# A change to a kernel

A Trainium2 kernel in raw Bass. Each change is traced through the code before it is run; then its result is given, and at the end why.

## The inputs

From the reference program:

~~~python
kernel_name = 'mk_cond_seq_d2_seqx_r4_830f2a'
~~~

The reference program's inputs, by name, type and shape:

~~~text
x: float32 [8, 512, 256]
cond_256: float32 [8, 64]
L0_cond_attn_gamma_w: float32 [256, 64]
L0_cond_attn_beta_w: float32 [256, 64]
L0_cond_W_q: float32 [256, 256]
L0_cond_W_k: float32 [256, 256]
L0_cond_W_v: float32 [256, 256]
L0_cond_W_o: float32 [256, 256]
L0_cond_attn_alpha_w: float32 [256, 64]
L0_cond_ffn_gamma_w: float32 [256, 64]
L0_cond_ffn_beta_w: float32 [256, 64]
L0_cond_gate_w: float32 [1024, 256]
L0_cond_hidden_w: float32 [1024, 256]
L0_cond_out_w: float32 [256, 1024]
L0_cond_out_b: float32 [256]
L0_cond_ffn_alpha_w: float32 [256, 64]
L1_cond_norm_w: float32 [256, 64]
L1_cond_up_w: float32 [2048, 256]
L1_cond_down_w: float32 [256, 1024]
~~~

## The kernel

This version passes the check below. Parts that the changes do not touch are left out, as marked.

~~~python
from contextlib import ExitStack
import concourse.bass as bass
from concourse import mybir
F32 = mybir.dt.float32
F32R = mybir.dt.float32r
F16 = mybir.dt.float16
BF16 = mybir.dt.bfloat16
ALU = mybir.AluOpType
ACT = mybir.ActivationFunctionType
AX_X = mybir.AxisListType.X
P = 128
EPS = 1e-6
QUANT_EPS = 1e-5
ROUND = 12582912.0
P_SHIFT = 6.931471805599453
def build(nc, x, cond, w, out):
    B, S, D = x.shape
    C = cond.shape[1]
    F = w["gate_w"].shape[0]
    H = 16
    DH = D // H
    SCALE = (H / D) ** 0.5
    KD = D // P
    KF = F // P
    TT = S // P
    HT = P // DH
    NPART = 3
    KROWS = 6 * DH
    VW = NPART * DH + 1
    Q_PARTS = (0, 1, 2, 0, 1, 0)
    K_PARTS = (0, 0, 0, 1, 1, 2)
    NCH = 2 * KF
    HALF = S // 2
    STEPS = 2 * H
# ... lines 35 to 41 left out
    T_OT = T_PV + STEPS + 1
    T_OP = (T_OT + 3, T_OT + 4)
    T_SQ2, T_XN2, T_XT2, T_H2, T_HH2, T_HL2 = [T_OT + n for n in (5, 7, 8, 9, 10, 11)]
    T_GH = [T_OT + 13 + n * 15 // 16 for n in range(NCH)]
# ... lines 46 to 48 left out
    NP_BUF = 4
# ... lines 50 to 53 left out
    NSC = 5
    with ExitStack() as ctx:
        def sb(name, shape, dt=F32):
            return ctx.enter_context(nc.sbuf_tensor(name, shape, dt))
# ... lines 58 to 65 left out
        x2_d = nc.dram_tensor("x2_d", (B, S, D), F32).ap()
# ... lines 67 to 70 left out
        wup = wgh
        ident = sb("ident", [P, P], F32)
        ident_bf = sb("ident_bf", [P, P], BF16)
        ones = sb("ones", [P, P], F32)
        half_pow = sb("half_pow", [P, TT], F32)
# ... lines 76 to 82 left out
        table = sb("table", [P, NSC * KD, B])
        cur = sb("cur", [P, 2, NSC * KD])
        wabs = sb("wabs", [P, 1])
        wmean = sb("wmean", [P, 1])
        winv = sb("winv", [P, 1])
        wdeq = sb("wdeq", [P, 1])
        xa = sb("xa", [P, TT, D])
        xr = sb("xr", [P, TT, D])
        x1 = sb("x1", [P, TT, D])
# ... lines 92 to 94 left out
        xn = sb("xn", [P, TT, D])
        stat = sb("stat", [P, 2, 3, TT])
        h32 = sb("h32", [P, KD, S])
        hp = [sb(f"hp{i}", [P, KD, S], F32R) for i in range(2)]
        hs = [sb(f"hs{i}", [P, KD, S], F32R) for i in range(2)]
# ... lines 100 to 108 left out
        pl = sb("pl", [P, NP_BUF, 2 * S], F16)
        osum = sb("osum", [P, 2 * TT, DH])
        orec = sb("orec", [P, 2 * TT])
        o = sb("o", [P, TT, D])
        oT = hs
# ... lines 114 to 116 left out
        xn_flat = xn[:, :, :].rearrange("p t d -> p (t d)")
        rest = xt + [xn_flat[:, 0:S], xn_flat[:, S:2 * S]]
        a32 = sb("a32", [P, 2, HALF])
        a2 = [sb(f"a2{i}", [P, 2, HALF], F32R) for i in range(2)]
        wdown = vst[:, :, :, :].rearrange("p t h w -> p (t h w)")[:, 0:KF * D].rearrange("p (k n) -> p k n", n=D)
        ge = p32
        hb = [qst[:, 4 * i:4 * i + 4, :].bitcast(F32).rearrange("p a b -> p (a b)") for i in range(2)]
# ... lines 124 to 130 stand in the diff
        raw_out = stage_q[:, 4 * KD * D:4 * KD * D + KD * F].rearrange("p (n i) -> p n i", i=F)
        raw_gh = stage_k.rearrange("p (n i) -> p n i", i=D)
        raw_up = stage_q.rearrange("p (n i) -> p n i", i=D)
        raw_down = stage_k[:, 0:KD * F]
        tern_t = stage_k[:, KD * F:2 * KD * F]
        tern = tern_t.bitcast(BF16)[:, 0:KD * F]
        core = ps("core", [P, 4, 512])
        smb = [core[:, n, :] for n in range(2)]
        stb = [core[:, 2 + n, :] for n in range(2)]
# ... lines 140 to 146 stand in the diff
        names = """past raw_load raw_up_load raw_down_load cond_load ob_load ident_set consts_set cond_t cond_tc cw_t cw_tc
        tab_mm tab_copy row_mm row_copy row_ob alpha_stored kones
        wt_t wt_hi wt_lo cur_set cur2_set
        xa_load xr_load al_load sq1 ms1 rs1 xn1 xt1 h32_1 hh1 hl1
        qk_mm qk_h qk_r qk_m qk_l v_mm v_h v_r v_m v_l parts0_st parts1_st v_st stack0_ld stack1_ld v0_ld v1_ld
        smax_mm smax shift_t shift_c shift_st shift_ld
        st_mm exp_ ph_ pl_pool pl_dve pv_mm o_sum o_rec o_norm
# ... lines 154 to 160 stand in the diff
            v = b * per + k
            if isinstance(v, int) and (v <= 0 or b >= B):
                return
            eng.wait_ge(s[name], v)
        def past(eng, b):
            if not isinstance(b, int):
                eng.sem_inc(s["past"], 1)
        def need_low(eng, b, m):
            n = sum(k <= m % STEPS for k in ON_DVE)
            if m % STEPS in ON_DVE:
                need(eng, "pl_dve", N_DVE, b + m // STEPS, n)
            else:
                need(eng, "pl_pool", N_POOL, b + m // STEPS, m % STEPS + 1 - n)
        def run_pipeline(eng, iteration):
            for i in (-1, 0, 1):
                iteration(i, i >= 1, i >= 0, True)
            with eng.Fori(2, B - 1) as i:
                iteration(i, True, True, True)
            for i in (B - 1, B):
                iteration(i, True, i < B, False)
        def timeline(i, prev, here, prep):
            there = (prep, here, prev)
            def at(z, t):
                return [i + 1 - t // STEPS] if t % STEPS == z and there[t // STEPS] else []
            def stream(z, t0):
# ... lines 186 to 191 stand in the diff
                     [t[:, :, :].rearrange("p k n -> p (k n)")[:, 512 * g:512 * g + 512] for t in dst])
                    for g in range(len(tiles) // 4)]
        def cols(raw):
            return lambda r, k: raw[:, r, k * P:(k + 1) * P]
        WG = (groups(cols(raw_qkvo), 3 * KD, KD, wqkv)
              + groups(cols(raw_qkvo[:, 3 * KD:4 * KD, :]), KD, KD, wo)
              + groups(cols(raw_gh), 2 * KF, KD, wgh)
              + groups(cols(raw_out), KD, KF, wout))
        WG_UP = groups(cols(raw_up), 2 * KF, KD, wup)
        block = ctx.enter_context(nc.Block())
        def rows_of(t, b):
            return t[bass.ds(b, 1), :, :].rearrange("o (t p) d -> p (o t) d", p=P)
        @block.sync
        def _(sp):
            def need_sp(name, per, b, k):
                need(sp, name, per, b, k)
                past(sp, b)
            sp.dma_start(condr[:, :], cond).then_inc(s["cond_load"], 16)
            for i, n in enumerate(KINDS):
                sp.dma_start(cw[:, i, :, :], w[n].rearrange("(k p) c -> p k c", p=P)).then_inc(s["cond_load"], 16)
            sp.dma_start(obrow[:, :], w["out_b"].rearrange("(o d) -> o d", o=1).broadcast_to([B, D])).then_inc(s["ob_load"], 16)
            for i, n in enumerate(("W_q", "W_k", "W_v", "W_o")):
                sp.dma_start(raw_qkvo[:, KD * i:KD * i + KD, :], w[n].rearrange("(r p) i -> p r i", p=P)).then_inc(s["raw_load"], 16)
            for i, n in enumerate(("gate_w", "hidden_w")):
                sp.dma_start(raw_gh[:, KF * i:KF * i + KF, :], w[n].rearrange("(r p) i -> p r i", p=P)).then_inc(s["raw_load"], 16)
            sp.dma_start(raw_out, w["out_w"].rearrange("(r p) i -> p r i", p=P)).then_inc(s["raw_load"], 16)
            sp.wait_ge(s["row_ob"], 1)
            sp.dma_start(alpha_d, arow[:, :]).then_inc(s["alpha_stored"], 16)
            sp.wait_ge(s["alpha_stored"], 16)
            def stack(b, tile):
                for n in range(2):
                    need_sp(f"parts{n}_st", 16 * KD, b, 16 * (tile + 1))
                need_sp("st_mm", 2 * STEPS, b - 1, HT * 4 * (tile + 1))
                for st, which, parts in ((qst, 0, Q_PARTS), (kst, 1, K_PARTS)):
                    for g, part in enumerate(parts):
                        sp.dma_start(st[g * DH:(g + 1) * DH, tile * HT:(tile + 1) * HT, :],
                                     parts_d[bass.ds(b, 1), which, part, tile * P:(tile + 1) * P, :].rearrange("o (h d) t -> d (o h) t", d=DH)).then_inc(s[f"stack{tile}_ld"], 16)
            def v_load(b, tile):
                need_sp("v_st", 16, b, 16)
                need_sp("pv_mm", STEPS, b - 1, HT * 2 * (tile + 1))
                h0 = tile * HT
                sp.dma_start(vst[:, :, h0:h0 + HT, :],
                             v_d[bass.ds(b, 1), :, :, h0:h0 + HT, :].rearrange("o p t h w -> p (o t) (h w)")).then_inc(s[f"v{tile}_ld"], 16)
            def shift(b, g):
                n0, n1 = g * GROUP * TT, (g + 1) * GROUP * TT
                need_sp("shift_c", 5 * (H // GROUP), b, 5 * (g + 1))
                sp.dma_start(shift_d[bass.ds(b, 1), :, n0:n1, :].rearrange("o n m t -> m (o n) t"), shift3[:, :, :]).then_inc(s["shift_st"], 16)
                need_sp("shift_st", 16 * (H // GROUP), b, 16 * (g + 1))
                need_sp("st_mm", 2 * STEPS, b - 1, 4 * GROUP * (g + 1))
                sp.dma_start(qst[KROWS:KROWS + NPART, g * GROUP:(g + 1) * GROUP, :],
                             shift_d[bass.ds(b, 1), :, n0:n1, :].rearrange("o n (h j) t -> (o n) h (j t)", h=GROUP)).then_inc(s["shift_ld"], 16)
            def store_parts(b, j):
                need_sp("qk_l", 2 * KD, b, j + 1)
                sp.dma_start(parts_d[bass.ds(b, 1), j % 2, :, (j // 2) * P:(j // 2 + 1) * P, :].rearrange("o n p t -> p (o n) t"),
# ... lines 246 to 251 stand in the diff
                    sp.dma_start(xa[:, :, :], rows_of(x, nxt)).then_inc(s["xa_load"], 16)
                if prev:
                    need_sp("x1_", 2, last, 0)
                    sp.dma_start(xr[:, :, :], rows_of(x, last)).then_inc(s["xr_load"], 16)
                    need_sp("yt", 2, last, 0)
                    need_sp("x1b", 1, last, 0)
                    sp.dma_start(al[:, :], alpha_d[bass.ds(last, 1), :].broadcast_to([P, 3 * D])).then_inc(s["al_load"], 16)
                if here:
                    v_load(i, 1)
                    shift(i, 1)
                if prep:
                    store_parts(nxt, 0)
                    store_parts(nxt, 1)
                if here:
                    shift(i, 2)
                if prep:
                    store_parts(nxt, 2)
                    store_parts(nxt, 3)
                    if isinstance(i, int) and i == -1:
                        sp.wait_ge(s["wt_hi"], len(WG))
                        sp.wait_ge(s["wt_lo"], len(WG))
                    stack(nxt, 0)
                    need_sp("v_l", TT, nxt, TT)
                    sp.dma_start(v_d[bass.ds(nxt, 1), :, :, :, :].rearrange("o p t h w -> p (o t h w)"), v3[:, :, :, :]).then_inc(s["v_st"], 16)
                    v_load(nxt, 0)
                if here:
                    shift(i, 3)
                if prep:
                    shift(nxt, 0)
                    stack(nxt, 1)
                if prev:
# ... lines 283 to 304 stand in the diff
            pool.memset(ident_bf[:, :], 0.0).then_inc(s["ident_set"], 1)
            pool.wait_ge(s["ident_set"], 2)
            for m in (ident, ident_bf):
                pool.affine_select(out=m[:, :], in_=m[:, :], compare_op=ALU.not_equal, fill=1.0, base=0,
                                   pattern=[[-1, P]], channel_multiplier=1).then_inc(s["ident_set"], 1)
            pool.memset(ones[:, :], 1.0).then_inc(s["consts_set"], 1)
            pool.memset(half_pow[:, :], -0.5).then_inc(s["consts_set"], 1)
# ... lines 312 to 316 left out
            def rstd(b, i):
                need(pool, f"sq{i}", TT, b, TT)
                past(pool, b)
                st = stat[:, i % 2]
                pool.tensor_scalar(st[:, 1, :], st[:, 0, :], 1.0 / D, EPS, ALU.mult, ALU.add).then_inc(s[f"ms{i}"], 1)
                need(pool, f"ms{i}", 1, b, 1)
                pool.tensor_tensor(st[:, 2, :], st[:, 1, :], half_pow[:, :], ALU.pow).then_inc(s[f"rs{i}"], 1)
            def h_lo(b, i, h):
                for k in range(KD):
                    need(pool, f"hh{i}", KD, b, k + 1)
                    pool.tensor_tensor(h[1][:, k, :], h32[:, k, :], h[0][:, k, :].bitcast(F32), ALU.subtract).then_inc(s[f"hl{i}"], 1)
            def low(b, m):
                need(pool, "ph_", STEPS, b, m + 1)
                need(pool, "pv_mm", STEPS, b, m + 1 - NP_BUF)
                pool.tensor_tensor(pl[:, m % NP_BUF, :], p32[:, m % NP_BUF, :], ph[:, m % NP_BUF, :], ALU.subtract).then_inc(s["pl_pool"], 1)
            def qk_parts(b, j):
                need(pool, "qk_r", 2 * KD, b, j + 1)
                past(pool, b)
                pool.tensor_scalar(qk3[:, j % 2, 1, :], rest[j], 1.0, 0.0, ALU.mult, ALU.add).then_inc(s["qk_m"], 1)
                need(pool, "qk_m", 2 * KD, b, j + 1)
                pool.tensor_tensor(qk3[:, j % 2, 2, :], rest[j], qk3[:, j % 2, 1, :], ALU.subtract).then_inc(s["qk_l"], 1)
            def v_parts(b, j):
                for t in (2 * j, 2 * j + 1):
# ... lines 340 to 342 left out
                    pool.tensor_scalar(v3[:, t, :, DH:2 * DH], res, 1.0, 0.0, ALU.mult, ALU.add).then_inc(s["v_m"], 1)
                    need(pool, "v_m", TT, b, t + 1)
                    pool.tensor_tensor(v3[:, t, :, 2 * DH:3 * DH], res, v3[:, t, :, DH:2 * DH], ALU.subtract).then_inc(s["v_l"], 1)
            def bias(b):
                need(pool, "xn2", TT, b, TT)
                need(pool, "al_load", 16, b, 16)
                pool.tensor_tensor(x1[:, :, :], x1[:, :, :], al[:, 2 * D:3 * D].unsqueeze(1).broadcast_to([P, TT, D]), ALU.add).then_inc(s["x1b"], 1)
            def a_low(b, n):
                need(pool, "ah", NCH, b, n + 1)
                need(pool, "y_mm", NCH, b, n - 1)
                pool.tensor_tensor(a2[1][:, n % 2, :], a32[:, n % 2, :], a2[0][:, n % 2, :].bitcast(F32), ALU.subtract).then_inc(s["a_lo"], 1)
            def iteration(i, *there):
                at, stream = timeline(i, *there)
                for z in range(STEPS):
                    for b in at(z, T_SQ1):
# ... lines 358 to 363 stand in the diff
                    for b in at(z, T_HL1):
                        h_lo(b, 1, hp)
                    for b in at(z, T_HL2):
                        h_lo(b, 2, hs)
                    for j, t in enumerate(T_QK):
                        for b in at(z, t + 2):
                            qk_parts(b, j)
                    for j, t in enumerate(T_V):
                        for b in at(z, t + 2):
# ... lines 373 to 394 stand in the diff
                for g, (_, dst) in enumerate(gs):
                    act.wait_ge(s[t_sem], g + 1)
                    act.copy(dst[0], wbank[g % 4][:, :]).then_inc(s[hi_sem], 1)
            split_hi(WG, "wt_t", "wt_hi", "wt_lo")
            def squares(b, i, src):
                for t in range(TT):
                    act.activation(xn[:, t, :], src[:, t, :], ACT.Square, accum_out=stat[:, i % 2, 0, t:t + 1]).then_inc(s[f"sq{i}"], 1)
            def h_hi(b, i, h):
                for k in range(KD):
                    need(act, f"h32_{i}", KD, b, k + 1)
                    act.copy(h[0][:, k, :], h32[:, k, :]).then_inc(s[f"hh{i}"], 1)
            def exp(b, m):
                for k in range(2):
                    need(act, "st_mm", 2 * STEPS, b, 2 * m + k + 1)
                    if k == 0:
                        need_low(act, b, m - NP_BUF)
                    act.activation(p32[:, m % NP_BUF, k * S:(k + 1) * S], stb[k], ACT.Exp, scale=SCALE).then_inc(s["exp_"], 1)
            def high(b, m):
                need(act, "exp_", 2 * STEPS, b, 2 * m + 2)
                need(act, "pv_mm", STEPS, b, m + 1 - NP_BUF)
                act.copy(ph[:, m % NP_BUF, :], p32[:, m % NP_BUF, :]).then_inc(s["ph_"], 1)
            def tanh(b, n):
# ... lines 417 to 420 left out
                act.activation(th[:, n % 2, :], gen[n % 2][:, 0:HALF], ACT.Tanh, scale=0.5).then_inc(s["tanh_"], 1)
            def a_high(b, n):
                need(act, "a_", NCH, b, n + 1)
                need(act, "y_mm", NCH, b, n - 1)
                act.copy(a2[0][:, n % 2, :], a32[:, n % 2, :]).then_inc(s["ah"], 1)
            def qk_high(b, j):
                need(act, "qk_mm", 2 * KD, b, j + 1)
                need(act, f"parts{j % 2}_st", 16 * KD, b, 16 * (j // 2))
                act.copy(qk3[:, j % 2, 0, :], gen[QK_BANK[j]][:, :]).then_inc(s["qk_h"], 1)
# ... lines 430 to 433 left out
            def o_high(b):
                need(act, "gh_mm", NCH, b, 0)
                for k in range(KD):
                    need(act, "o_t", KD, b, k + 1)
                    act.copy(hs[0][:, k, :], gen[OT_BANK[k]][:, :]).then_inc(s["oh"], 1)
            def iteration(i, *there):
                at, stream = timeline(i, *there)
                for z in range(STEPS):
# ... lines 442 to 457 left out
                    for b in at(z, T_SQ2):
                        need(act, "x1_", 2, b, 2)
                        need(act, "xt1", KD, b + 2, KD)
                        squares(b, 2, x1)
                    for b in at(z, T_HH2):
                        h_hi(b, 2, hs)
                    for n, t in enumerate(T_GH):
                        for b in at(z, t + 1):
                            tanh(b, n)
                        for b in at(z, t + 2):
                            a_high(b, n)
                    for b, m in stream(z, T_ST):
                        exp(b, m)
                    for b, m in stream(z, T_ST + 1):
# ... lines 472 to 489 stand in the diff
            dve.tensor_copy(condT[:, :], gen[0][0:C, 0:B]).then_inc(s["cond_tc"], 1)
            dve.wait_ge(s["cw_t"], 1)
            n_cwT = len(KINDS) * D
            dve.tensor_copy(p32_flat[0:C, n_cw:n_cw + n_cwT], core_flat[0:C, 0:n_cwT]).then_inc(s["cw_tc"], 1)
            dve.wait_ge(s["tab_mm"], 1)
            nt = NSC * KD
            dve.tensor_copy(table[:, 0:nt - KD, :].rearrange("p n b -> p (n b)"), gen[1][:, 0:(nt - KD) * B]).then_inc(s["tab_copy"], 1)
            dve.tensor_scalar(table[:, nt - KD:nt, :].rearrange("p n b -> p (n b)"), gen[1][:, (nt - KD) * B:nt * B], 1.0, None, ALU.add).then_inc(s["tab_copy"], 1)
            dve.wait_ge(s["row_mm"], 1)
            dve.tensor_copy(arow[:, 0:2 * D], pvb[0:B, :]).then_inc(s["row_copy"], 1)
            dve.wait_ge(s["row_copy"], 1)
            dve.wait_ge(s["ob_load"], 16)
            dve.tensor_tensor(arow[:, 2 * D:3 * D], arow[:, D:2 * D], obrow[:, :], ALU.mult).then_inc(s["row_ob"], 1)
            def split_lo(gs, hi_sem, lo_sem):
                for g, (_, dst) in enumerate(gs):
                    dve.wait_ge(s[hi_sem], g + 1)
                    dve.tensor_tensor(dst[1], wbank[g % 4][:, :], dst[0].bitcast(F32), ALU.subtract).then_inc(s[lo_sem], 1)
            split_lo(WG, "wt_hi", "wt_lo")
            dve.wait_ge(s["tab_copy"], 2)
            def xnorm(b, i, src):
                need(dve, f"rs{i}", 1, b, 1)
                for t in range(TT):
                    dve.tensor_scalar(xn[:, t, :], src[:, t, :], stat[:, i % 2, 2, t:t + 1], None, ALU.mult).then_inc(s[f"xn{i}"], 1)
            def affine(b, i, gamma, beta, c):
                for k in range(KD):
                    need(dve, f"xt{i}", KD, b, k + 1)
                    scale = cur[:, c, gamma * KD + k:gamma * KD + k + 1]
                    if beta is None:
                        dve.tensor_scalar(h32[:, k, :], gen[XT_BANK[k]][:, :], scale, None, ALU.mult).then_inc(s[f"h32_{i}"], 1)
                    else:
                        dve.tensor_scalar(h32[:, k, :], gen[XT_BANK[k]][:, :], scale, cur[:, c, beta * KD + k:beta * KD + k + 1],
                                          ALU.mult, ALU.add).then_inc(s[f"h32_{i}"], 1)
            def tiles(t):
                return t.rearrange("p (t d) -> p t d", t=2)
            def scaled(name, to, src, col):
                dve.tensor_tensor(tiles(to), tiles(src[:, :]),
                                  al[:, col:col + D].unsqueeze(1).broadcast_to([P, 2, D]), ALU.mult).then_inc(s[name], 1)
# ... lines 527 to 599 left out
            def iteration(i, *there):
                at, stream = timeline(i, *there)
                for z in range(STEPS):
# ... lines 603 to 612 left out
                        dve.tensor_copy(cur[:, 0, :].unsqueeze(2), table[:, :, bass.ds(b, 1)]).then_inc(s["cur_set"], 1)
# ... lines 614 to 620 left out
                    for b in at(z, T_XN2):
                        dve.tensor_copy(cur[:, 1, :].unsqueeze(2), table[:, :, bass.ds(b, 1)]).then_inc(s["cur2_set"], 1)
# ... lines 623 to 641 left out
                    for c in range(2):
                        for b in at(z, T_DOWN[KF * (c + 1) - 1] + 1):
                            second_residual(b, c)
            run_pipeline(dve, iteration)
            dve.wait_ge(s["raw_down_load"], 16)
            dve.tensor_reduce(wabs[:, :], raw_down, AX_X, ALU.add, apply_absolute_value=True).then_inc(s["wsum"], 1)
            dve.wait_ge(s["wsum_mm"], 1)
            dve.tensor_scalar(wmean[:, :], gen[0][:, 0:1], 1.0 / (D * F), QUANT_EPS, ALU.mult, ALU.max).then_inc(s["wq_"], 1)
            dve.wait_ge(s["wq_"], 1)
            dve.reciprocal(winv[:, :], wmean[:, :]).then_inc(s["wq_"], 1)
            dve.wait_ge(s["wq_"], 2)
            dve.tensor_scalar(tern_t, raw_down, winv[:, 0:1], 1.0, ALU.mult, ALU.min).then_inc(s["wq_"], 1)
            dve.wait_ge(s["wq_"], 3)
            dve.tensor_scalar(raw_down, tern_t, -1.0, ROUND, ALU.max, ALU.add).then_inc(s["wq_"], 1)
            dve.wait_ge(s["wq_"], 4)
            dve.tensor_scalar(tern, raw_down, ROUND, None, ALU.subtract).then_inc(s["tern"], 1)
# ... lines 658 to 712 stand in the diff
                passes = [(l[a], r[c]) for l, r in terms for a, c in ((0, 0), (0, 1), (1, 0))]
                for i, (l, r) in enumerate(passes):
                    last = pe.matmul(out_, l, r, start=start and i == 0, stop=stop and i == len(passes) - 1, **kw)
                return last
            pe.wait_ge(s["ident_set"], 4)
            pe.wait_ge(s["cond_load"], 16 * (1 + len(KINDS)))
            pe.transpose(gen[0][0:C, 0:B], condr[:, :], ident[0:B, 0:B]).then_inc(s["cond_t"], 1)
            for i in range(len(KINDS)):
                for k in range(KD):
                    last = pe.transpose(core_flat[0:C, (i * KD + k) * P:(i * KD + k + 1) * P], cw[:, i, k, :], ident[:, :])
            last.then_inc(s["cw_t"], 1)
            pe.wait_ge(s["cond_tc"], 1)
            pe.wait_ge(s["cw_tc"], 1)
            for i in range(NSC):
                for k in range(KD):
                    n = i * KD + k
                    last = pe.matmul(gen[1][:, n * B:(n + 1) * B], cwT[:, i, k * P:(k + 1) * P], condT[:, :], start=True, stop=True)
            last.then_inc(s["tab_mm"], 1)
            pe.matmul(pvb[0:B, :], condT[:, :], cwT[:, NSC:NSC + 2, :].rearrange("c n d -> c (n d)"), start=True, stop=True).then_inc(s["row_mm"], 1)
            pe.wait_ge(s["tab_copy"], 2)
            pe.wait_ge(s["row_copy"], 1)
            def transpose_weights(gs, t_sem, lo_sem):
                for g, (src, _) in enumerate(gs):
                    if g >= 4:
                        pe.wait_ge(s[lo_sem], g - 3)
                    for i, a in enumerate(src):
                        last = pe.transpose(wbank[g % 4][:, i * P:(i + 1) * P], a, ident[:, :])
                    last.then_inc(s[t_sem], 1)
# ... lines 741 to 744 left out
            def norm_t(b, i):
                need(pe, f"xn{i}", TT, b, TT)
                for k in range(KD):
                    for t in range(TT):
                        last = pe.transpose(gen[XT_BANK[k]][:, t * P:(t + 1) * P], xn[:, t, k * P:(k + 1) * P], ident[:, :])
                    last.then_inc(s[f"xt{i}"], 1)
            def col(pair, k, a, n):
                return [t[:, k, a:a + n] for t in pair]
# ... lines 753 to 762 left out
            def scores(b, m):
# ... lines 764 to 766 left out
                for k in range(2):
                    need(pe, "exp_", 2 * STEPS, b, 2 * m + k - 1)
                    k0 = (2 * (m % 2) + k) * P
                    last = pe.matmul(stb[k], kst[0:KROWS + NPART, h, k0:k0 + P], qst[0:KROWS + NPART, h, :], start=True, stop=True)
                    last.then_inc(s["st_mm"], 1)
            def weighted(b, m):
# ... lines 773 to 779 left out
                for q in range(TT):
                    for k in range(2):
                        for part in (ph, pl):
                            a, w0 = k * S + q * P, ((h % 2) * TT + q) * VW
                            last = pe.matmul(pvb[:, w0:w0 + VW], part[:, m % NP_BUF, a:a + P], vst[:, 2 * (m % 2) + k, h, :],
# ... lines 785 to 794 left out
            def project_v(b, j):
# ... lines 796 to 798 left out
                for t in range(2):
                    last = exact(gen[V_BANK[j]][:, t * D:(t + 1) * D],
                                 [(col(hp, k, (2 * j + t) * P, P), col(wqkv, k, 2 * D, D)) for k in range(KD)])
                last.then_inc(s["v_mm"], 1)
            def turn_o(b):
# ... lines 804 to 806 left out
                for k in range(KD):
                    for t in range(TT):
                        last = pe.transpose(gen[OT_BANK[k]][:, t * P:(t + 1) * P], o[:, t, k * P:(k + 1) * P], ident[:, :])
                    last.then_inc(s["o_t"], 1)
            def project_o(b, c):
# ... lines 812 to 816 left out
                for t in range(2):
                    last = exact(gen[OP_BANK[c]][:, t * D:(t + 1) * D],
                                 [(col(oT, k, (2 * c + t) * P, P), col(wo, k, 0, D)) for k in range(KD)])
                last.then_inc(s["oproj"], 1)
            def gate_hidden(b, n):
# ... lines 822 to 826 left out
                for k2 in range(2):
                    last = exact(gen[n % 2][:, k2 * HALF:(k2 + 1) * HALF],
                                 [(col(wgh, k, k2 * F + j * P, P), col(hs, k, c * HALF, HALF)) for k in range(KD)])
                last.then_inc(s["gh_mm"], 1)
            def swiglu_down(b, n):
# ... lines 832 to 838 left out
                for t in range(2):
                    last = exact(gen[Y_BANK][:, t * D:(t + 1) * D],
# ... lines 841 to 843 left out
            def iteration(i, *there):
                at, stream = timeline(i, *there)
                for z in range(STEPS):
# ... lines 847 to 886 left out
                    for n, t in enumerate(T_DOWN):
                        for b in at(z, t):
                            swiglu_down(b, n)
            run_pipeline(pe, iteration)
            pe.wait_ge(s["x2_"], 2 * B)
            pe.wait_ge(s["wsum"], 1)
            pe.matmul(gen[0][:, 0:1], ones[:, :], wabs[:, :], start=True, stop=True).then_inc(s["wsum_mm"], 1)
            pe.wait_ge(s["tern"], 1)
            down_t = core_flat[:, 0:KD * P * KF // 2].bitcast(BF16)
            for j in range(KF):
                for r in range(KD):
                    last = pe.transpose(down_t[:, (j * KD + r) * P:(j * KD + r + 1) * P], tern[:, r * F + j * P:r * F + (j + 1) * P], ident_bf[:, :])
            last.then_inc(s["tern_t_"], 1)
            pe.wait_ge(s["raw_up_load"], 16)
# ... lines 901 to 940 stand in the diff
_INS = ["x", "cond_256"] + ["L0_cond_" + n for n in _L0] + ["L1_cond_" + n for n in _L1]
def kernel(**inputs):
    import numpy as _np
    import concourse.bacc as _bacc
    from concourse.bass_utils import run_bass_kernel_spmd as _run
    nc = _bacc.Bacc("TRN2", target_bir_lowering=False, num_devices=1)
# ... lines 947 to 956 left out
~~~

## The check

Each version is built for the chip and then run in the instruction-level simulator with its race detector on. The run must end, and the outputs must be finite and agree with the reference within bounds. A version can fail by a data race, a semaphore race, a deadlock, NaN or inf, wrong values, a read of memory that it has not written, or a refusal by the build. The simulator fills memory that was never written with NaN and refuses most reads of bytes that still belong to an earlier tile. The race detector takes semaphore waits and drains, with what follows from them, as order. Queue order serves between TensorE's matmuls and transposes, except in the row-tile case below; on another engine it does not order a compute instruction's write after an earlier compute instruction's read, whatever the distance. It also counts as data races, when nothing orders them, two engines on one PSUM bank and 32-partition quadrant, reads included; two matmuls from different row tiles of one tiling mode into one bank and quadrant; and two Pool instructions in which different Q7 cores both read or both write the same 16 partitions, the cores being counted from each operand's start partition. A wait on an engine's compute instruction covers its earlier compute instructions. Most reads of SBUF or PSUM bytes last written under another tensor's name are refused, padding included.

## Change 1, to the kernel above

~~~diff
--- before.py
+++ after.py
@@ -124,7 +124,7 @@
         q32 = [qst[:, 8 + 4 * i:12 + 4 * i, :].bitcast(F32).rearrange("p a b -> p (a b)") for i in range(2)]
         qi = [kst[:, 2 * i:2 * i + 2, :].rearrange("p a b -> p (a b)") for i in range(2)]
         qT = [kst[:, 4 + 2 * i:6 + 2 * i, :].rearrange("p a b -> p (a b)") for i in range(2)]
-        qs = sb("qs", [P, 2, 4])
+        qs = sb("qs", [P, TT, 4])
         stage_q = qst[:, :, :].rearrange("p h t -> p (h t)").bitcast(F32)
         stage_k = kst[:, :, :].rearrange("p h t -> p (h t)").bitcast(F32)
         raw_qkvo = stage_q[:, 0:4 * KD * D].rearrange("p (n i) -> p n i", i=D)
@@ -140,7 +140,9 @@
         core_flat = core[:, :, :].rearrange("p a b -> p (a b)")
         pvb = ps("pvb", [P, 512])
         gen = [ps(f"gen{i}", [P, 512]) for i in range(3)]
-        qtb = [pvb, gen[2]]
+        xt_bank = gen[0][:, 0:KD * P]
+        down_bank = gen[1][:, 0:D]
+        qt_bank = pvb[:, :].bitcast(BF16)
         XT_BANK, QK_BANK, V_BANK, OT_BANK, OP_BANK = (2, 0), (0, 1, 1, 2), (0, 2), (0, 1), (1, 2)
         Y_BANK = 2
         wbank = gen + [pvb]
@@ -154,7 +156,8 @@
         o_t oh ol oproj xt_ x1_ x1b sq2 ms2 rs2 xn2 xt2 h32_2 hh2 hl2
         gh_mm tanh_ u_ a_ ah a_lo y_mm yt x2_ x2_st
         wsum wsum_mm wq_ tern tern_t_ tern_c up_t up_hi up_lo
-        x2_ld sq3 ms3 rs3 xn3 xt3 h32_3 hh3 hl3 g_mm v2_mm gelu hmul amax qscale q32_ qi_ q_t q_tc d_mm final out_st
+        x2_ld0 x2_ld1 x2_ld2 x2_ld3 xr_ld0 xr_ld1 xr_ld2 xr_ld3 out_st0 out_st1 out_st2 out_st3
+        sq3 ms3 rs3 xn3 xt3 h32_3 hh3 hl3 g_mm v2_mm gelu hmul amax qscale q32_ qi_ q_t q_tc d_mm final
         """.split()
         s = {n: sem(n) for n in names}
         def need(eng, name, per, b, k):
@@ -186,6 +189,13 @@
                 third = next(n for n in range(3) if t0 <= z + n * STEPS < t0 + STEPS)
                 return [(i + 1 - third, z + third * STEPS - t0)] if there[third] else []
             return at, stream
+        L_SQ3, L_XN3, L_XT3, L_H3, L_HH3 = -3, -2, -2, -1, -1
+        L_Q, L_QT, L_DOWN = 0, 1, 2
+        def tiles_at(i, prev, here, nxt):
+            def at(z, lag):
+                n = (z - lag) // TT
+                return [(i + n, (z - lag) % TT)] if (here, nxt, prev)[n] else []
+            return at
         def groups(raw, rows, kchunks, dst):
             tiles = [(r, k) for k in range(kchunks) for r in range(rows)]
             return [([raw(r, k) for r, k in tiles[4 * g:4 * g + 4]],
@@ -246,6 +256,10 @@
                              qk3[:, j % 2, :, :]).then_inc(s[f"parts{j % 2}_st"], 16)
             def iteration(i, prev, here, prep):
                 last, nxt = i - 1, i + 1
+                if not here and prev:
+                    sp.wait_ge(s["st_mm"], 2 * STEPS * B)
+                    sp.dma_start(raw_down.rearrange("p (r i) -> p r i", i=F), w["down_w"].rearrange("(r p) i -> p r i", p=P)).then_inc(s["raw_down_load"], 16)
+                    sp.dma_start(raw_up, w["up_w"].rearrange("(r p) i -> p r i", p=P)).then_inc(s["raw_up_load"], 16)
                 if prep:
                     need_sp("sq1", TT, nxt, 0)
                     need_sp("xn1", TT, nxt, 0)
@@ -283,22 +297,24 @@
                     need_sp("x2_", 2, last, 2)
                     sp.dma_start(rows_of(x2_d, last), x1[:, :, :]).then_inc(s["x2_st"], 16)
             run_pipeline(sp, iteration)
-            sp.wait_ge(s["st_mm"], 2 * STEPS * B)
-            sp.dma_start(raw_down.rearrange("p (r i) -> p r i", i=F), w["down_w"].rearrange("(r p) i -> p r i", p=P)).then_inc(s["raw_down_load"], 16)
-            sp.dma_start(raw_up, w["up_w"].rearrange("(r p) i -> p r i", p=P)).then_inc(s["raw_up_load"], 16)
             sp.wait_ge(s["x2_st"], 16 * B)
-            def sequence_b(b):
-                need_sp("sq3", TT, b, 0)
-                need_sp("xn3", TT, b, 0)
-                sp.dma_start(xa[:, :, :], rows_of(x2_d, b)).then_inc(s["x2_ld"], 16)
-                need_sp("final", TT, b, 0)
-                sp.dma_start(xr[:, :, :], rows_of(x2_d, b)).then_inc(s["xr_load"], 16)
-                need_sp("final", TT, b, TT)
-                sp.dma_start(rows_of(out, b), x1[:, :, :]).then_inc(s["out_st"], 16)
-            sequence_b(0)
-            with sp.Fori(1, B) as b:
-                sequence_b(b)
-            sp.wait_ge(s["out_st"], 16 * B)
+            def tile_of(t, b, n):
+                return t[bass.ds(b, 1), n * P:(n + 1) * P, :].rearrange("o p d -> p (o d)")
+            def iteration_b(i, *there):
+                at = tiles_at(i, *there)
+                for z in range(TT):
+                    for b, t in at(z, L_SQ3):
+                        need_sp("xn3", TT, b, t + 1 - TT)
+                        sp.dma_start(xa[:, t, :], tile_of(x2_d, b, t)).then_inc(s[f"x2_ld{t}"], 16)
+                    for b, t in at(z, L_DOWN):
+                        need_sp("final", TT, b, t + 1)
+                        sp.dma_start(tile_of(out, b, t), x1[:, t, :]).then_inc(s[f"out_st{t}"], 16)
+                    for b, t in at(z, 0):
+                        need_sp("final", TT, b, t + 1 - TT)
+                        sp.dma_start(xr[:, t, :], tile_of(x2_d, b, t)).then_inc(s[f"xr_ld{t}"], 16)
+            run_pipeline(sp, iteration_b)
+            for t in range(TT):
+                sp.wait_ge(s[f"out_st{t}"], 16 * B)
         @block.gpsimd
         def _(pool):
             pool.memset(ident[:, :], 0.0).then_inc(s["ident_set"], 1)
@@ -358,6 +374,9 @@
                         rstd(b, 1)
                     for b in at(z, T_SQ2 + 1):
                         rstd(b, 2)
+                    for n, t in enumerate(T_GH):
+                        for b in at(z, t + 2):
+                            a_low(b, n)
                     for b, m in stream(z, T_ST + 1):
                         if m not in ON_DVE:
                             low(b, m)
@@ -373,22 +392,32 @@
                             v_parts(b, j)
                     for b in at(z, T_BIAS):
                         bias(b)
-                    for n, t in enumerate(T_GH):
-                        for b in at(z, t + 2):
-                            a_low(b, n)
             run_pipeline(pool, iteration)
-            def sequence_b(b):
-                rstd(b, 3)
-                need(pool, "v2_mm", 2 * TT, b, 0)
-                h_lo(b, 3, hs)
-                for t in range(TT):
-                    need(pool, "q32_", TT, b, t + 1)
-                    need(pool, "q_t", TT, b, t - 1)
-                    past(pool, b)
-                    pool.tensor_scalar(qi[t % 2], q32[t % 2], -ROUND, 1.0, ALU.add, ALU.mult).then_inc(s["qi_"], 1)
-            sequence_b(0)
-            with pool.Fori(1, B) as b:
-                sequence_b(b)
+            def rstd_b(b, t):
+                need(pool, "sq3", TT, b, t + 1)
+                past(pool, b)
+                pool.tensor_scalar(stat[:, 0, 1, t:t + 1], stat[:, 0, 0, t:t + 1], 1.0 / D, EPS, ALU.mult, ALU.add).then_inc(s["ms3"], 1)
+                need(pool, "ms3", TT, b, t + 1)
+                pool.tensor_tensor(stat[:, 0, 2, t:t + 1], stat[:, 0, 1, t:t + 1], half_pow[:, 0:1], ALU.pow).then_inc(s["rs3"], 1)
+            def h_lo_b(b, t):
+                need(pool, "hh3", TT, b, t + 1)
+                a = slice(t * P, (t + 1) * P)
+                pool.tensor_tensor(hs[1][:, :, a], h32[:, :, a], hs[0][:, :, a].bitcast(F32), ALU.subtract).then_inc(s["hl3"], 1)
+            def integers(b, t):
+                need(pool, "q32_", TT, b, t + 1)
+                need(pool, "q_t", TT, b, t - 1)
+                past(pool, b)
+                pool.tensor_scalar(qi[t % 2], q32[t % 2], -ROUND, 1.0, ALU.add, ALU.mult).then_inc(s["qi_"], 1)
+            def iteration_b(i, *there):
+                at = tiles_at(i, *there)
+                for z in range(TT):
+                    for b, t in at(z, L_SQ3):
+                        rstd_b(b, t)
+                    for b, t in at(z, L_HH3):
+                        h_lo_b(b, t)
+                    for b, t in at(z, L_Q):
+                        integers(b, t)
+            run_pipeline(pool, iteration_b)
         @block.scalar
         def _(act):
             def split_hi(gs, t_sem, hi_sem, lo_sem):
@@ -472,18 +501,24 @@
                         high(b, m)
             run_pipeline(act, iteration)
             split_hi(WG_UP, "up_t", "up_hi", "up_lo")
-            def sequence_b(b):
-                need(act, "x2_ld", 16, b, 16)
-                squares(b, 3, xa)
-                need(act, "v2_mm", 2 * TT, b, 0)
-                h_hi(b, 3, hs)
-                for i in range(2 * TT):
-                    need(act, "g_mm", 2 * TT, b, i + 1)
-                    need(act, "hmul", 2 * TT, b, i - 1)
-                    act.activation(ge[:, i % 2, 0:S], smb[i % 2], ACT.Gelu).then_inc(s["gelu"], 1)
-            sequence_b(0)
-            with act.Fori(1, B) as b:
-                sequence_b(b)
+            def iteration_b(i, *there):
+                at = tiles_at(i, *there)
+                for z in range(TT):
+                    for b, t in at(z, L_HH3):
+                        need(act, "h32_3", KD * TT, b, KD * (t + 1))
+                        need(act, "v2_mm", 2 * TT, b, 2 * (t + 1 - TT))
+                        a = slice(t * P, (t + 1) * P)
+                        act.copy(hs[0][:, :, a], h32[:, :, a]).then_inc(s["hh3"], 1)
+                    for b, t in at(z, L_SQ3):
+                        need(act, f"x2_ld{t}", 16, b, 16)
+                        need(act, "xt3", TT, b, t + 1 - TT)
+                        act.activation(xn[:, t, :], xa[:, t, :], ACT.Square, accum_out=stat[:, 0, 0, t:t + 1]).then_inc(s["sq3"], 1)
+                    for b, t in at(z, 0):
+                        for c in range(2):
+                            need(act, "g_mm", 2 * TT, b, 2 * t + c + 1)
+                            need(act, "hmul", 2 * TT, b, 2 * t + c - 1)
+                            act.activation(ge[:, c, 0:S], smb[c], ACT.Gelu).then_inc(s["gelu"], 1)
+            run_pipeline(act, iteration_b)
         @block.vector
         def _(dve):
             dve.wait_ge(s["cond_t"], 1)
@@ -658,55 +693,62 @@
             dve.wait_ge(s["tern_t_"], 1)
             dve.tensor_copy(wdown[:, :, :].rearrange("p k n -> p (k n)"), core_flat[:, 0:KD * P * KF // 2].bitcast(BF16)).then_inc(s["tern_c"], 1)
             split_lo(WG_UP, "up_hi", "up_lo")
-            def sequence_b(b):
-                dve.tensor_copy(cur[:, 0, :].unsqueeze(2), table[:, :, bass.ds(b, 1)]).then_inc(s["cur_set"], 1)
-                xnorm(b, 3, xa)
-                need(dve, "cur_set", 1, b, B + 1)
-                affine(b, 3, 4, None, 0)
-                def h_mul(i):
-                    t, c = i // 2, i % 2
-                    need(dve, "gelu", 2 * TT, b, i + 1)
-                    need(dve, "v2_mm", 2 * TT, b, i + 1)
-                    dve.tensor_tensor(hb[t % 2][:, c * S:(c + 1) * S], stb[i % 2], ge[:, i % 2, 0:S], ALU.mult).then_inc(s["hmul"], 1)
-                def quantise(t):
-                    need(dve, "hmul", 2 * TT, b, 2 * t + 2)
-                    q = [qs[:, t % 2, n:n + 1] for n in range(4)]
-                    dve.tensor_reduce(q[0], hb[t % 2], AX_X, ALU.max, apply_absolute_value=True).then_inc(s["amax"], 1)
-                    need(dve, "amax", TT, b, t + 1)
-                    dve.tensor_scalar(q[1], q[0], QUANT_EPS, 1.0 / 127.0, ALU.max, ALU.mult).then_inc(s["qscale"], 1)
-                    need(dve, "qscale", 3 * TT, b, 3 * t + 1)
-                    dve.reciprocal(q[2], q[1]).then_inc(s["qscale"], 1)
-                    dve.tensor_scalar(q[3], q[1], wmean[:, 0:1], None, ALU.mult).then_inc(s["qscale"], 1)
-                    need(dve, "qscale", 3 * TT, b, 3 * t + 3)
-                    need(dve, "qi_", TT, b, t - 1)
-                    dve.tensor_scalar(q32[t % 2], hb[t % 2], q[2], ROUND, ALU.mult, ALU.add).then_inc(s["q32_"], 1)
-                def q_copy(t):
-                    need(dve, "q_t", TT, b, t + 1)
-                    need(dve, "d_mm", TT, b, t - 1)
-                    dve.tensor_scalar(qT[t % 2], qtb[t % 2][:, :].bitcast(BF16), 127.0, -128.0, ALU.min, ALU.max).then_inc(s["q_tc"], 1)
-                def finish(t):
-                    need(dve, "d_mm", TT, b, t + 1)
-                    dve.scalar_tensor_tensor(out=x1[:, t, :], in0=gen[t % 2][:, 0:D], scalar=qs[:, t % 2, 3:4],
-                                             in1=xr[:, t, :], op0=ALU.mult, op1=ALU.add).then_inc(s["final"], 1)
-                h_mul(0)
-                h_mul(1)
-                quantise(0)
-                need(dve, "xr_load", 16, b, 16 * B + 16)
-                need(dve, "out_st", 16, b, 0)
-                for t in range(1, TT):
-                    h_mul(2 * t)
-                    h_mul(2 * t + 1)
-                    q_copy(t - 1)
-                    if t >= 2:
-                        finish(t - 2)
-                    quantise(t)
-                q_copy(TT - 1)
-                finish(TT - 2)
-                finish(TT - 1)
-            dve.wait_ge(s["x2_st"], 16 * B)
-            sequence_b(0)
-            with dve.Fori(1, B) as b:
-                sequence_b(b)
+            def norm_b(b, t):
+                if t == 0:
+                    need(dve, "h32_3", KD * TT, b, 0)
+                    dve.tensor_copy(cur[:, 0, :].unsqueeze(2), table[:, :, bass.ds(b, 1)]).then_inc(s["cur_set"], 1)
+                need(dve, "rs3", TT, b, t + 1)
+                dve.tensor_scalar(xn[:, t, :], xa[:, t, :], stat[:, 0, 2, t:t + 1], None, ALU.mult).then_inc(s["xn3"], 1)
+            def scale_b(b, t):
+                need(dve, "xt3", TT, b, t + 1)
+                if t == 0:
+                    need(dve, "cur_set", 1, b, B + 1)
+                for k in range(KD):
+                    dve.tensor_scalar(h32[:, k, t * P:(t + 1) * P], xt_bank[:, k * P:(k + 1) * P], cur[:, 0, 4 * KD + k:4 * KD + k + 1],
+                                      None, ALU.mult).then_inc(s["h32_3"], 1)
+            def h_mul(b, t, c):
+                need(dve, "gelu", 2 * TT, b, 2 * t + c + 1)
+                need(dve, "v2_mm", 2 * TT, b, 2 * t + c + 1)
+                dve.tensor_tensor(hb[t % 2][:, c * S:(c + 1) * S], stb[c], ge[:, c, 0:S], ALU.mult).then_inc(s["hmul"], 1)
+            def quantise(b, t):
+                need(dve, "hmul", 2 * TT, b, 2 * t + 2)
+                q = [qs[:, t, n:n + 1] for n in range(4)]
+                dve.tensor_reduce(q[0], hb[t % 2], AX_X, ALU.max, apply_absolute_value=True).then_inc(s["amax"], 1)
+                need(dve, "amax", TT, b, t + 1)
+                dve.tensor_scalar(q[1], q[0], QUANT_EPS, 1.0 / 127.0, ALU.max, ALU.mult).then_inc(s["qscale"], 1)
+                need(dve, "qscale", 3 * TT, b, 3 * t + 1)
+                dve.reciprocal(q[2], q[1]).then_inc(s["qscale"], 1)
+                dve.tensor_scalar(q[3], q[1], wmean[:, 0:1], None, ALU.mult).then_inc(s["qscale"], 1)
+                need(dve, "qscale", 3 * TT, b, 3 * t + 3)
+                need(dve, "qi_", TT, b, t - 1)
+                dve.tensor_scalar(q32[t % 2], hb[t % 2], q[2], ROUND, ALU.mult, ALU.add).then_inc(s["q32_"], 1)
+            def q_copy(b, t):
+                need(dve, "q_t", TT, b, t + 1)
+                need(dve, "d_mm", TT, b, t - 1)
+                dve.tensor_scalar(qT[t % 2], qt_bank, 127.0, -128.0, ALU.min, ALU.max).then_inc(s["q_tc"], 1)
+            def finish(b, t):
+                need(dve, "d_mm", TT, b, t + 1)
+                need(dve, f"xr_ld{t}", 16, b, 16)
+                need(dve, f"out_st{t}", 16, b, 0)
+                dve.scalar_tensor_tensor(out=x1[:, t, :], in0=down_bank, scalar=qs[:, t, 3:4],
+                                         in1=xr[:, t, :], op0=ALU.mult, op1=ALU.add).then_inc(s["final"], 1)
+            def iteration_b(i, *there):
+                at = tiles_at(i, *there)
+                for z in range(TT):
+                    for b, t in at(z, L_H3):
+                        scale_b(b, t)
+                    for b, t in at(z, L_XN3):
+                        norm_b(b, t)
+                    for b, t in at(z, 0):
+                        h_mul(b, t, 0)
+                    for b, t in at(z, L_DOWN):
+                        finish(b, t)
+                    for b, t in at(z, 0):
+                        h_mul(b, t, 1)
+                        quantise(b, t)
+                    for b, t in at(z, L_QT):
+                        q_copy(b, t)
+            run_pipeline(dve, iteration_b)
         @block.tensor
         def _(pe):
             def exact(out_, terms, start=True, stop=True, **kw):
@@ -901,40 +943,44 @@
             transpose_weights(WG_UP, "up_t", "up_lo")
             pe.wait_ge(s["up_lo"], len(WG_UP))
             pe.wait_ge(s["tern_c"], 1)
-            def sequence_b(b):
-                norm_t(b, 3)
-                need(pe, "hh3", KD, b, KD)
-                need(pe, "hl3", KD, b, KD)
-                def unit(i):
-                    t, c = i // 2, i % 2
-                    for which, first, sem_, free in ((0, F, "g_mm", "gelu"), (1, 0, "v2_mm", "hmul")):
-                        need(pe, free, 2 * TT, b, i - 1)
-                        exact((smb, stb)[which][i % 2],
-                              [(col(hs, k, t * P, P), col(wup, k, first + c * S, S)) for k in range(KD)]).then_inc(s[sem_], 1)
-                def q_transpose(t):
-                    need(pe, "qi_", TT, b, t + 1)
-                    need(pe, "q_tc", TT, b, t - 1)
-                    for j in range(KF):
-                        last = pe.transpose(qtb[t % 2][:, :].bitcast(BF16)[:, j * P:(j + 1) * P], qi[t % 2][:, j * P:(j + 1) * P], ident_bf[:, :])
-                    last.then_inc(s["q_t"], 1)
-                def down(t):
-                    need(pe, "q_tc", TT, b, t + 1)
-                    need(pe, "final", TT, b, t - 1)
-                    for j in range(KF):
-                        last = pe.matmul(gen[t % 2][:, 0:D], qT[t % 2][:, j * P:(j + 1) * P], wdown[:, j, :], start=(j == 0), stop=(j == KF - 1))
-                    last.then_inc(s["d_mm"], 1)
-                unit(0)
-                unit(1)
-                for t in range(1, TT):
-                    unit(2 * t)
-                    unit(2 * t + 1)
-                    q_transpose(t - 1)
-                    down(t - 1)
-                q_transpose(TT - 1)
-                down(TT - 1)
-            sequence_b(0)
-            with pe.Fori(1, B) as b:
-                sequence_b(b)
+            def norm_t_b(b, t):
+                need(pe, "xn3", TT, b, t + 1)
+                need(pe, "h32_3", KD * TT, b, KD * t)
+                for k in range(KD):
+                    last = pe.transpose(xt_bank[:, k * P:(k + 1) * P], xn[:, t, k * P:(k + 1) * P], ident[:, :])
+                last.then_inc(s["xt3"], 1)
+            def unit(b, t, c):
+                if c == 0:
+                    need(pe, "hl3", TT, b, t + 1)
+                for bank, first, sem_, free in ((smb[c], F, "g_mm", "gelu"), (stb[c], 0, "v2_mm", "hmul")):
+                    need(pe, free, 2 * TT, b, 2 * t + c - 1)
+                    exact(bank, [(col(hs, k, t * P, P), col(wup, k, first + c * S, S)) for k in range(KD)]).then_inc(s[sem_], 1)
+            def q_transpose(b, t):
+                need(pe, "qi_", TT, b, t + 1)
+                need(pe, "q_tc", TT, b, t)
+                for j in range(KF):
+                    last = pe.transpose(qt_bank[:, j * P:(j + 1) * P], qi[t % 2][:, j * P:(j + 1) * P], ident_bf[:, :])
+                last.then_inc(s["q_t"], 1)
+            def down(b, t):
+                need(pe, "q_tc", TT, b, t + 1)
+                need(pe, "final", TT, b, t)
+                for j in range(KF):
+                    last = pe.matmul(down_bank, qT[t % 2][:, j * P:(j + 1) * P], wdown[:, j, :], start=(j == 0), stop=(j == KF - 1))
+                last.then_inc(s["d_mm"], 1)
+            def iteration_b(i, *there):
+                at = tiles_at(i, *there)
+                for z in range(TT):
+                    for b, t in at(z, 0):
+                        unit(b, t, 0)
+                    for b, t in at(z, L_DOWN):
+                        down(b, t)
+                    for b, t in at(z, 0):
+                        unit(b, t, 1)
+                    for b, t in at(z, L_QT):
+                        q_transpose(b, t)
+                    for b, t in at(z, L_XT3):
+                        norm_t_b(b, t)
+            run_pipeline(pe, iteration_b)
 _L0 = ("attn_gamma_w", "attn_beta_w", "W_q", "W_k", "W_v", "W_o", "attn_alpha_w", "ffn_gamma_w", "ffn_beta_w",
        "gate_w", "hidden_w", "out_w", "out_b", "ffn_alpha_w")
 _L1 = ("norm_w", "up_w", "down_w")
~~~

### Trace

1. The hunks, in order.
 - `qs` grows from `[P, 2, 4]` to `[P, TT, 4]`.
 - `qtb` gives way to `xt_bank` (gen[0]), `down_bank` (gen[1]) and `qt_bank` (pvb as BF16).
 - Semaphores become per-tile `x2_ld0..3`, `xr_ld0..3`, `out_st0..3`.
 - `tiles_at` and lags L_* are new.
 - SP: raw_down/raw_up loads move to the top of iteration B; phase two becomes `iteration_b`.
 - Pool: `a_low` moves ahead of `low`; `rstd_b`, `h_lo_b`, `integers` are new.
 - ACT, DVE and PE: `sequence_b` becomes `iteration_b` on xn, stat[:,0], h32, hs, ge, hb, q32, qi, qT, x1. DVE loses `dve.wait_ge(s["x2_st"], 16 * B)`.

2. Sizes. The DVE bias row `2*D` fills 512 columns, so D=256 and KD=2. XT_BANK tiles of TT*P fill a bank, so S=512 and TT=4. hb holds 4*512*2/4=1024 floats, so F=1024 and KF=8. `qt_bank` needs 8*128=1024 BF16, exactly the 2 KiB of pvb. `xt_bank` and `down_bank` use 256 columns each. The semaphore list grows by ten to roughly 130, against the 256 on the core, of which some are reserved.

3. `tiles_at`: `n = (z - lag) // TT` indexes `(here, nxt, prev)`. Lag -3: z=0 gives tile 3 of batch i, z=1..3 give tiles 0..2 of i+1. Lag 2: z=0,1 give tiles 2,3 of i-1. At i=-1 only nxt is live; at i=B only prev. Every (b,t) appears once per stage. With g=4b+t, a stage of lag L runs at slot g+L.

4. Moved weight loads. `not here and prev` holds only at i=B. Could `st_mm` reach `2*STEPS*B` while SP has yet to issue iteration B's xr and al loads? All stack, v and shift loads of batch B-1 are issued by iteration B-1. Scores end before weighting ends, and T_OT = T_PV+STEPS+1 puts the projection and, behind it, the residual, which reads xr/al, later. No cycle. Do the loads overwrite live bytes? kst and qst are read by scores, all counted; weighting reads vst. hb, q32, qi, qT belong to phase two. No printed line reads them in that tail.

5. `a_low` moved. Could Pool block before `low`? `low(b,m)` needs `ph_`, which ACT issues in the same slot after `a_high`, and `a_high` already waits on the same `y_mm`. So `low` in its own slot already stands behind `ah`. Later work (h_lo, qk_parts) stood behind `low` likewise, except in ON_DVE slots. There a_low follows gate work of two slots earlier; the DVE lines producing `a_` are left out, and nothing printed closes a cycle.

6. The dropped DVE wait on `x2_st`. finish writes x1[:,t,:], which the last x2 store reads. finish waits on `xr_ld{t}`; SP issues that load after `sp.wait_ge(s["x2_st"], 16 * B)`. The order is transitive. ACT's first Square waits on `x2_ld{t}`, issued after the same wait, so xn and stat[:,0] from phase one are closed too. cur[:,0] at b=0: DVE passed `wsum_mm`, which follows its own `wsum`, covering earlier affine reads.

7. Normalisation loop for tile g. The xa load needs xn3 of g-4. ACT Square writes xn and stat[0,0,t] after `xt3` of g-4, and xt3 implies xn3, rs3 and ms3 of g-4, closing Pool's rewrites of stat[0,1,t] and stat[0,2,t] as well. DVE overwrites xn after rs3. PE writes xt_bank after `h32_3` at KD*t, so all earlier scales have read it. Does DVE overwrite h32 of tile g while Pool reads g-4? xt3(g) issues after unit(g-2), which waited on hl3(g-2). Closed. hs[0] waits on v2_mm of g-4; hs[1] follows hh3.

8. cur. At z=2 DVE runs scale_b(b,3), then norm_b(b+1,0), which waits for `h32_3` at 8(b+1) before rewriting cur. scale_b at t=0 waits for cur_set B+b+1; phase one printed one increment per batch. Counts agree.

9. Gate and quantise. unit(t,c) waits gelu and hmul at 2t+c-1, so the same bank's previous use is finished. Is the DVE rewrite of hb[t%2] ordered behind its own read in quantise(t-2)? Queue order does not serve. unit(t,0) waits hmul ≥ 2t-1, an instruction of tile t-1 that follows quantise(t-2), and h_mul waits v2_mm. Closed. The same chain covers qs[:,t] against finish(b-1,t), at slot g-2. Inside quantise, amax, qscale 3t+1 and 3t+3 guard each read.

10. Single banks. q_transpose waits q_tc ≥ t; down waits final ≥ t; so PE never writes pvb or gen[1] beside a DVE read, which the Trainium skill's PSUM page names as an error. qT waits d_mm t-1, qi waits q_t t-1, q32 waits qi_ t-1: two buffers each. The earlier wbank use is closed by `up_lo`, core by `tern_c`.

11. Deadlock by slot z. PE: unit 0, down(z-2), unit 1, q_transpose(z-1), norm(z+2). DVE: scale(z+1), norm(z+2), h_mul 0, finish(z-2), h_mul 1, quantise(z), q_copy(z-1). down needs q_tc of slot z-1; finish needs only down; norm(z+2) on PE needs DVE's early items, and scale(z+1) needs PE slot z-1. Pool's integers needs q32_(z), with rstd and h_lo placed before; DVE's rs3 came from slot z-1. ACT's Square precedes gelu. SP waits on final(z-2), needing xr issued at slot z-2, and issues x2 first. No cycle. First trip: rstd(0,0) at z=1, norm at z=2, scale at z=3 of i=-1, unit at i=0. Last: finish(B-1,3) at z=1 of i=B.

12. DMA semaphores. Each per-tile semaphore has one DMA in flight: the next xa load follows xn3, the next xr load follows final, the next store follows a final that waited `out_st{t}`. The skill's warning about two DMAs sharing one count does not bite.

13. Values. tile_of takes rows n*P..(n+1)*P, matching `(t p)`. wmean scaling, clamps and the 4*KD+k gamma index are unchanged.

14. The riskiest access is finish's write of x1 without the direct x2_st wait; `need(dve, f"xr_ld{t}", 16, b, 16)` closes it. Residual risk lies in the left-out DVE lines around a_low. The forecast is a pass.

Verdict before the run: it passes the check (chance of passing: 84 in 100).

### Result

The version passed the check.

## Why change 1 passed

A near version failed with a data race:

~~~text
RaceCondition: Single-core race (core 0)
WRITE(cur) without proper synchronization with prior op READ(cur) which is DVE instruction #1536, but this WRITE is only synchronized with DVE instructions through #1533.
Prior Instruction I-6048 : DVE TensorScalarPtr wait:S[xt3]>=4 out=[dt.float32@h32_set+384:[[1024, 128], [1, 128]]] in=[dt.float32@gen0_set:[[512, 128], [1, 128]], dt.float32@cur_set+8:[[20, 128], [1, 1]]] op0=AluOpType.mult reverse0=False op1=AluOpType.bypass reverse1=False apply_transpose=False is_tensor_scalar_addr=False is_scalar_tensor_tensor=False is_tensor_tensor_scan=False negate_second_output=False  update:S[h32_3]++1
[cut]
~~~

From that version to this one:

~~~diff
--- before.py
+++ after.py
@@ -696,4 +696,5 @@
             def norm_b(b, t):
                 if t == 0:
+                    need(dve, "h32_3", KD * TT, b, 0)
                     dve.tensor_copy(cur[:, 0, :].unsqueeze(2), table[:, :, bass.ds(b, 1)]).then_inc(s["cur_set"], 1)
                 need(dve, "rs3", TT, b, t + 1)
~~~

`cur[:, 0, :]` has one copy. In slot `z == 2` of `iteration_b`, DVE runs `scale_b(b, 3)`, which reads it. Then `norm_b(b + 1, 0)` rewrites it for the next batch, as the next DVE work.

The check's stated rule decides: off TensorE, queue order does not order a compute instruction's write after an earlier compute instruction's read. `need(dve, "h32_3", KD * TT, b, 0)` supplies the order. With `KD = 2` and `TT = 4`, batch 1 waits for 8, the eight scale increments of batch 0. The `rs3` wait comes after the copy and cannot cover it.

The near version lacks only this line. Its message names the WRITE of `cur` against I-6048, a DVE read at `cur_set+8` that waits `S[xt3]>=4` and writes `h32_set+384`: batch 0, tile 3, `k = 0`. The write was synchronised only through #1533; the read is #1536.

In the earlier passing kernel the rest of `sequence_b` lay between: its `h_mul` waited on `v2_mm`, whose matmuls followed `hh3`, hence the affine reads. Pipelining brought the write next to the read. Whether the chip would misread without the wait is not run.

The trace in hindsight. Step 8 decided it: it found `scale_b(b,3)` directly before `norm_b(b+1,0)` and closed the pair with `h32_3` at 8(b+1), the exact line that the near version lacks. Step 11 is false at "finish needs only down": `finish` also waits on `xr_ld{t}` and `out_st{t}`, as steps 6 and 12 themselves use; the no-cycle finding stands. Step 5 rested on left-out DVE lines, and step 2's size of `hb` assumed an unprinted dtype. Step 2 is also wrong to call the `2*D` row a bias row: the term with `out_b` is `arow[:, 2*D:3*D]`; D=256 still follows from the copy out of `pvb`. The simulated pass settles the doubt about the moved `a_low`. Step 14 ranked the `x1` write riskiest; the run shown bears on `cur`.

To carry over. When a per-batch loop becomes a tile pipeline, check each single-copy per-batch buffer for a rewrite that now directly follows its last read on the same non-TensorE engine, and find the wait that counts that read.
